# A change to a kernel

A Trainium2 kernel in Tile for eight cores. Each change is traced through the code before it is run; then its result is given, and at the end why.

## The inputs

From the reference program:

~~~python
kernel_name = 'mk_adaln_d2_jaxref_r8_11a483'
~~~

The reference program's inputs, by name, type and shape, before any split over the cores:

~~~text
L0_attn_inputs: bfloat16 [8, 1024, 128]
L0_attn_Wq: bfloat16 [128, 32]
L0_attn_Wk: bfloat16 [128, 32]
L0_attn_Wvdown: bfloat16 [128, 32]
L0_attn_Wvup: bfloat16 [32, 128]
L0_ffn_Wg: bfloat16 [128, 128]
L0_ffn_bg: bfloat16 [128]
L0_ffn_We: bfloat16 [8, 128, 128]
L0_ffn_be: bfloat16 [8, 128]
L0_c: bfloat16 [8, 128]
L0_wmod: bfloat16 [128, 768]
L1_attn_Wq: bfloat16 [128, 128]
L1_attn_Wk: bfloat16 [128, 128]
L1_attn_Wv: bfloat16 [128, 128]
L1_attn_Wout: bfloat16 [128, 128]
L1_attn_bout: bfloat16 [128]
L1_ffn_W1: bfloat16 [8, 512, 128]
L1_ffn_b1: bfloat16 [8, 512]
L1_ffn_W2: bfloat16 [8, 128, 512]
L1_ffn_b2: bfloat16 [8, 128]
L1_c: bfloat16 [8, 128]
L1_wmod: bfloat16 [128, 768]
~~~

## The kernel

This version passes the check below.

~~~python
import numpy as np
import concourse.bass as bass
import concourse.tile as tile
from concourse import mybir
F32 = mybir.dt.float32
BF = mybir.dt.bfloat16
F16 = mybir.dt.float16
U32 = mybir.dt.uint32
ALU = mybir.AluOpType
ACTF = mybir.ActivationFunctionType
AX = mybir.AxisListType
ALL8 = ("core_a", "core_b", "hbm")
NEG = -1e30
EPS = 1e-5
def input_shard_spec():
    return {
        "L0_attn_inputs": (ALL8, None, None),
        "L0_c": (ALL8, None),
        "L1_c": (ALL8, None),
        "L1_ffn_W1": (ALL8, None, None),
        "L1_ffn_b1": (ALL8, None),
        "L1_ffn_W2": (ALL8, None, None),
        "L1_ffn_b2": (ALL8, None),
    }
def _constants():
    ident = np.eye(128, dtype=np.float32)
    cmask = np.where(np.arange(128)[None, :] > np.arange(128)[:, None], NEG, 0.0).astype(np.float32)
    iota8 = np.tile(np.arange(8, dtype=np.float32), (128, 1))
    hm = (np.arange(128)[:, None] // 8 == np.arange(16)[None, :]).astype(np.float32)
    return np.concatenate([ident, cmask, iota8, hm], 1).astype(np.float32)
def kernel(tc, ins, outs):
    nc = tc.nc
    out = outs[0]
    V, S, P, T = nc.vector, nc.scalar, nc.gpsimd, nc.tensor
    consts_np = _constants()
    NC = consts_np.shape[1]
    ctab = nc.inline_tensor(consts_np)
    with (
        tc.sbuf_pool(name="w", bufs=1) as w,
        tc.sbuf_pool(name="big", bufs=1) as big,
        tc.sbuf_pool(name="wk", bufs=4) as wk,
        tc.sbuf_pool(name="pp", bufs=4) as pp,
        tc.psum_pool(name="ps", bufs=1) as ps,
    ):
        mode = {"start": True, "n": 0}
        def mt(dt=F32):
            cols = 512 if dt == F32 else 1024
            if mode["start"]:
                mode["n"] += 1
                if mode["n"] % 4:
                    return ps.tile([128, cols], dt, name="mx", tag="mx", bufs=6, offset=4096)
            return ps.tile([128, cols], dt, name="m", tag="m", bufs=2, offset=0)
        S.preload_act_table_set("natural_log_exp_and_others")
        x = big.tile([128, 8, 128], BF, name="x")
        cst = w.tile([128, NC], F32, name="cst")
        csil = w.tile([128, 2], BF, name="csil")
        wm = [w.tile([128, 768], BF, name=f"wm{i}") for i in range(2)]
        xin = ins["L0_attn_inputs"][0].rearrange("(c p) d -> p c d", p=128)
        nc.sync.dma_start(out=x[:, 0:4, :], in_=xin[:, 0:4, :])
        nc.scalar.dma_start(out=wm[0][:], in_=ins["L0_wmod"][:])
        nc.sync.dma_start(out=csil[:, 0:1], in_=ins["L0_c"][:].rearrange("a p -> p a"))
        nc.scalar.dma_start(out=cst[:], in_=ctab[:])
        nc.sync.dma_start(out=x[:, 4:8, :], in_=xin[:, 4:8, :])
        nc.sync.dma_start(out=csil[:, 1:2], in_=ins["L1_c"][:].rearrange("a p -> p a"))
        wq0 = w.tile([128, 96], BF, name="wq0")
        nc.gpsimd.dma_start(out=wq0[:, 0:32], in_=ins["L0_attn_Wq"][:])
        nc.gpsimd.dma_start(out=wq0[:, 32:64], in_=ins["L0_attn_Wk"][:])
        nc.gpsimd.dma_start(out=wq0[:, 64:96], in_=ins["L0_attn_Wvdown"][:])
        wvup = w.tile([32, 128], BF, name="wvup")
        nc.gpsimd.dma_start(out=wvup[:], in_=ins["L0_attn_Wvup"][:])
        wgb = w.tile([128, 128], BF, name="wgb")
        nc.sync.dma_start(out=wgb[:], in_=ins["L0_ffn_Wg"][:])
        we = w.tile([128, 8, 128], BF, name="we")
        nc.sync.dma_start(out=we[:], in_=ins["L0_ffn_We"][:].rearrange("e d f -> d e f"))
        bgp = w.tile([128, 128], BF, name="bgp")
        bep = w.tile([128, 128], BF, name="bep")
        P.memset(bgp[:], 0.0)
        P.memset(bep[:], 0.0)
        nc.gpsimd.dma_start(out=bgp[0:1, :], in_=ins["L0_ffn_bg"][:].rearrange("(a b) -> a b", a=1))
        nc.gpsimd.dma_start(out=bep[0:8, :], in_=ins["L0_ffn_be"][:])
        wl1 = w.tile([128, 4, 128], BF, name="wl1")
        for n, k in enumerate(("Wq", "Wk", "Wv", "Wout")):
            nc.sync.dma_start(out=wl1[:, n, :], in_=ins["L1_attn_" + k][:])
        nc.sync.dma_start(out=wm[1][:], in_=ins["L1_wmod"][:])
        bout = w.tile([128, 128], BF, name="bout")
        nc.sync.dma_start(out=bout[:], in_=ins["L1_attn_bout"][:].rearrange("(a b) -> a b", a=1).to_broadcast([128, 128]))
        b2b = w.tile([128, 128], BF, name="b2b")
        nc.sync.dma_start(out=b2b[:], in_=ins["L1_ffn_b2"][:].to_broadcast([128, 128]))
        w1 = w.tile([128, 4, 128], BF, name="w1")
        nc.sync.dma_start(out=w1[:], in_=ins["L1_ffn_W1"][0].rearrange("(n p) h -> p n h", p=128))
        w2 = w.tile([128, 512], BF, name="w2")
        nc.sync.dma_start(out=w2[:], in_=ins["L1_ffn_W2"][0])
        b1 = w.tile([128, 4], BF, name="b1")
        nc.sync.dma_start(out=b1[:], in_=ins["L1_ffn_b1"][:].rearrange("a (n p) -> p (a n)", p=128))
        identf = cst[:, 0:128]
        cmf = cst[:, 128:256]
        iota8 = cst[:, 256:264]
        hmf = cst[:, 264:280]
        identb = w.tile([128, 128], BF, name="identb")
        V.tensor_copy(identb[:], identf)
        identh = w.tile([128, 128], F16, name="identh")
        V.tensor_copy(identh[:], identf)
        cmb = w.tile([128, 128], BF, name="cmb")
        V.tensor_copy(cmb[:], cmf)
        onesb = w.tile([128, 128], BF, name="onesb")
        V.memset(onesb[:], 1.0)
        e0 = w.tile([128, 128], BF, name="e0")
        V.memset(e0[:], 0.0)
        V.memset(e0[0:1, :], 1.0)
        epst = w.tile([128, 1], F32, name="epst")
        V.memset(epst[:], EPS)
        mhalf = w.tile([128, 1], F32, name="mhalf")
        V.memset(mhalf[:], -0.5)
        m8p = w.tile([128, 4, 128], BF, name="m8p")
        P.memset(m8p[:], 0.0)
        def ln_stats(src, n, tag, act):
            mv = wk.tile([128, n, 2], F32, name="mv" + tag)
            for c in range(n):
                st = wk.tile([128, 6], F32, name="st" + tag)
                V.bn_stats(st[:], src(c))
                V.bn_aggr(mv[:, c, :], st[:])
            rs = wk.tile([128, n], F32, name="rs" + tag)
            if act:
                S.activation(rs[:], mv[:, :, 1], ACTF.Ln, bias=epst[:])
                S.activation(rs[:], rs[:], ACTF.Exp, scale=-0.5)
            else:
                P.tensor_scalar(rs[:], mv[:, :, 1], EPS, 1.0, op0=ALU.add, op1=ALU.mult)
                P.tensor_tensor(rs[:], rs[:], mhalf[:, 0:1].to_broadcast([128, n]), op=ALU.pow)
            return mv, rs
        sil = w.tile([128, 2], F32, name="sil")
        colm, gate = [], []
        def silu(l):
            sl = slice(l, l + 1)
            S.activation(sil[:, sl], csil[:, sl], ACTF.Exp, scale=-1.0)
            V.tensor_scalar(sil[:, sl], sil[:, sl], 1.0, None, op0=ALU.add)
            V.reciprocal(sil[:, sl], sil[:, sl])
            V.tensor_tensor(sil[:, sl], sil[:, sl], csil[:, sl], op=ALU.mult)
        def modulation(l):
            wmf = w.tile([128, 768], F32, name=f"wmf{l}")
            if l == 0:
                S.copy(wmf[:], wm[l][:])
            else:
                P.tensor_copy(wmf[:], wm[l][:])
            pm = mt()
            for n, k in enumerate((0, 1, 3, 4)):
                T.matmul(pm[:, n:n + 1], lhsT=wmf[:, 128 * k:128 * k + 128], rhs=sil[:, l:l + 1], start=True, stop=True)
            cm = w.tile([128, 4], F32, name=f"colm{l}")
            V.tensor_copy(cm[:, 0:4:2], pm[:, 0:4:2])
            V.tensor_scalar(cm[:, 1:4:2], pm[:, 1:4:2], 1.0, None, op0=ALU.add)
            colm.append(cm)
            silb = w.tile([128, 128], F32, name=f"silb{l}")
            V.tensor_copy(silb[:], sil[:, l:l + 1].to_broadcast([128, 128]))
            pg = mt()
            T.matmul(pg[:, 0:128], lhsT=silb[:], rhs=wmf[:, 256:384], start=True, stop=True)
            T.matmul(pg[:, 128:256], lhsT=silb[:], rhs=wmf[:, 640:768], start=True, stop=True)
            g = w.tile([128, 256], F32, name=f"gate{l}")
            sg = wk.tile([128, 256], F32, name="sg")
            V.tensor_scalar(sg[:], pg[:, 0:256], 0.0, 2.0, op0=ALU.is_ge, op1=ALU.mult)
            V.tensor_scalar(sg[:], sg[:], -1.0, None, op0=ALU.add)
            V.tensor_tensor(g[:], pg[:, 0:256], sg[:], op=ALU.mult)
            V.scalar_tensor_tensor(g[:], g[:], 0.25, sg[:], op0=ALU.max, op1=ALU.mult)
            gate.append(g)
        silu(0)
        modulation(0)
        wq3 = w.tile([128, 96], F32, name="wq3")
        wk3 = w.tile([128, 96], F32, name="wk3")
        P.tensor_copy(wq3[:].rearrange("p (r d) -> p r d", r=3), wq0[:, 0:32].rearrange("p (r d) -> p r d", r=1).to_broadcast([128, 3, 32]))
        P.tensor_copy(wk3[:].rearrange("p (r d) -> p r d", r=3), wq0[:, 32:64].rearrange("p (r d) -> p r d", r=1).to_broadcast([128, 3, 32]))
        pw0 = mt(BF)
        T.transpose(pw0[0:32, 0:128], wq0[:, 64:96], identb[:])
        wvdT = w.tile([32, 128], BF, name="wvdT")
        V.tensor_copy(wvdT[:], pw0[0:32, 0:128])
        pwc = mt()
        T.matmul(pwc[:, 0:128], lhsT=wvdT[:], rhs=wvup[:], start=True, stop=True)
        wc = w.tile([128, 128], F32, name="wc")
        V.tensor_tensor(wc[:], pwc[:, 0:128], gate[0][:, 0:128], op=ALU.mult)
        hT = big.tile([128, 1024], F32, name="hT")
        Qst = big.tile([96, 1024], BF, name="Qst")
        Kst = big.tile([96, 1024], BF, name="Kst")
        Vh = big.tile([128, 8, 128], BF, name="Vh")
        Vl = big.tile([128, 8, 128], BF, name="Vl")
        for half in range(2):
            sl = slice(512 * half, 512 * half + 512)
            mv, rs = ln_stats(lambda c: x[:, 4 * half + c, :], 4, "a", True)
            pt = mt()
            for cc in range(4):
                c = half * 4 + cc
                xn = wk.tile([128, 128], F32, name="xn")
                (V if cc % 2 else P).tensor_scalar(xn[:], x[:, c, :], mv[:, cc, 0:1], rs[:, cc:cc + 1], op0=ALU.subtract, op1=ALU.mult)
                T.transpose(pt[:, 128 * cc:128 * cc + 128], xn[:], identf)
            S.activation(hT[:, sl], pt[:], ACTF.Identity, scale=colm[0][:, 1:2], bias=colm[0][:, 0:1])
            pq = mt()
            T.matmul(pq[0:96, :], lhsT=wq3[:], rhs=hT[:, sl], start=True, stop=True)
            S.copy(Qst[:, sl], pq[0:96, :])
            V.tensor_tensor(Qst[32:64, sl], pq[32:64, :], Qst[32:64, sl], op=ALU.subtract)
            pk = mt()
            T.matmul(pk[0:96, :], lhsT=wk3[:], rhs=hT[:, sl], start=True, stop=True)
            S.copy(Kst[:, sl], pk[0:96, :])
            V.tensor_tensor(Kst[64:96, sl], pk[64:96, :], Kst[64:96, sl], op=ALU.subtract)
            pv = mt()
            for cc in range(4):
                T.matmul(pv[:, 128 * cc:128 * cc + 128], lhsT=hT[:, 512 * half + 128 * cc:512 * half + 128 * cc + 128], rhs=wc[:], start=True, stop=True)
            vhs = Vh[:, 4 * half:4 * half + 4, :].rearrange("p a b -> p (a b)")
            S.copy(vhs, pv[:])
            V.tensor_tensor(Vl[:, 4 * half:4 * half + 4, :].rearrange("p a b -> p (a b)"), pv[:], vhs, op=ALU.subtract)
        U = w.tile([128, 7, 128], F32, name="U")
        Ub = w.tile([128, 7, 128], BF, name="Ub")
        P.tensor_copy(U[:, 6, :], Vh[:, 7, :])
        for i in range(5, -1, -1):
            P.tensor_tensor(U[:, i, :], U[:, i + 1, :], Vh[:, i + 1, :], op=ALU.add)
        P.tensor_copy(Ub[:], U[:])
        vrb = w.tile([128, 7, 128], F32, name="vrb")
        for a, b in ((0, 4), (4, 7)):
            pr = mt()
            T.matmul(pr[:, 0:128 * (b - a)], lhsT=onesb[:], rhs=Ub[:, a:b, :].rearrange("p a b -> p (a b)"), start=True, stop=True)
            S.copy(vrb[:, a:b, :].rearrange("p a b -> p (a b)"), pr[:, 0:128 * (b - a)])
        wgf = w.tile([128, 128], F32, name="wgf")
        P.tensor_copy(wgf[:], wgb[:])
        silu(1)
        modulation(1)
        hm = w.tile([128, 16, 128], BF, name="hm")
        P.tensor_copy(hm[:], hmf.rearrange("p (a b) -> p a b", b=1).to_broadcast([128, 16, 128]))
        wT = w.tile([128, 4, 128], BF, name="wT")
        pw = mt(BF)
        for n in range(4):
            T.transpose(pw[:, 128 * n:128 * n + 128], wl1[:, n, :], identb[:])
        V.tensor_copy(wT[:, 0:3, :], pw[:, 0:384].rearrange("p (a b) -> p a b", a=3))
        V.tensor_tensor(wT[:, 3, :], pw[:, 384:512], gate[1][:, 0:128], op=ALU.mult)
        boutg = w.tile([128, 128], F32, name="boutg")
        P.tensor_tensor(boutg[:], bout[:], gate[1][:, 0:128], op=ALU.mult)
        def ffn_weights():
            pw2 = mt(BF)
            for n in range(4):
                T.transpose(pw2[:, 128 * n:128 * n + 128], w2[:, 128 * n:128 * n + 128], identb[:])
            w2T = w.tile([128, 512], BF, name="w2T")
            V.tensor_copy(w2T[:], pw2[:, 0:512])
            pf = mt()
            for n in range(4):
                T.matmul(pf[:, 0:128], lhsT=w1[:, n, :], rhs=w2T[:, 128 * n:128 * n + 128], start=n == 0, stop=n == 3)
            wf = w.tile([128, 128], BF, name="wf")
            V.tensor_tensor(wf[:], pf[:, 0:128], gate[1][:, 128:256], op=ALU.mult)
            b1b = w.tile([128, 4, 128], BF, name="b1b")
            P.tensor_copy(b1b[:], b1[:].rearrange("p (a b) -> p a b", b=1).to_broadcast([128, 4, 128]))
            pb = mt()
            for n in range(4):
                T.matmul(pb[:, 0:128], lhsT=b1b[:, n, :], rhs=w2T[:, 128 * n:128 * n + 128], start=n == 0, stop=n == 3)
            bff = w.tile([128, 128], F32, name="bff")
            V.tensor_tensor(bff[:], pb[:, 0:128], b2b[:], op=ALU.add)
            P.tensor_tensor(bff[:], bff[:], gate[1][:, 128:256], op=ALU.mult)
            return wf, bff
        SC = float(32 ** -0.5)
        x2 = big.tile([128, 8, 128], F32, name="x2")
        x2b = big.tile([128, 8, 128], F32, name="x2b")
        QT = big.tile([128, 16, 1024], BF, name="QT")
        KT = big.tile([128, 1024], BF, name="KT")
        V1 = big.tile([128, 8, 16, 9], BF, name="V1")
        P.memset(V1[:], 1.0)
        def l0_chunk(i, early):
            def evac(o_, i_):
                if early:
                    S.copy(o_, i_)
                else:
                    V.tensor_copy(o_, i_)
            def evac_mod(o_, i_, sc, bi):
                if early:
                    S.activation(o_, i_, ACTF.Identity, scale=sc, bias=bi)
                else:
                    V.tensor_scalar(o_, i_, sc, bi, op0=ALU.mult, op1=ALU.add)
            qs = slice(128 * i, 128 * i + 128)
            W = 128 * (i + 1)
            S2 = wk.tile([128, 1024], F32, name="S2", bufs=3)
            m = wk.tile([128, 2], F32, name="mx")
            npc = (W + 511) // 512
            for pc in range(npc):
                w0, w1_ = 512 * pc, min(W, 512 * pc + 512)
                n = w1_ - w0
                pS = mt()
                last = pc == npc - 1
                T.matmul(pS[:, 0:n], lhsT=Qst[:, qs], rhs=Kst[:, w0:w1_], start=True, stop=not last)
                if last:
                    T.matmul(pS[:, n - 128:n], lhsT=identb[:], rhs=cmb[:], start=False, stop=True)
                tz = wk.tile([128, 512], BF, name="tz")
                V.tensor_scalar(tz[:, 0:n], pS[:, 0:n], 0.0, NEG, op0=ALU.is_equal, op1=ALU.mult)
                V.tensor_tensor_reduce(S2[:, w0:w1_], in0=pS[:, 0:n], in1=tz[:, 0:n], scale=1.0,
                                       scalar=(-3e38 if pc == 0 else m[:, 0:1]), op0=ALU.add, op1=ALU.max,
                                       accum_out=m[:, pc:pc + 1])
            mx = m[:, npc - 1:npc]
            nm = wk.tile([128, 1], F32, name="nm")
            P.tensor_scalar(nm[:], mx, -SC, 0.0, op0=ALU.mult, op1=ALU.add)
            l = wk.tile([128, 1], F32, name="l")
            Pr = wk.tile([128, 1024], F16, name="Pr", bufs=3)
            S.activation(Pr[:, 0:W], S2[:, 0:W], ACTF.Exp, scale=SC, bias=nm[:], accum_out=l[:])
            f = wk.tile([128, 1], F32, name="f")
            P.tensor_scalar(f[:], mx, -1e29, 1.0, op0=ALU.is_lt, op1=ALU.mult)
            if i < 7:
                l2 = wk.tile([128, 1], F32, name="l2")
                P.tensor_scalar(l2[:], f[:], float(1024 - W), l[:], op0=ALU.mult, op1=ALU.add)
                l = l2
            pt = mt(F16)
            for b in range(i + 1):
                T.transpose(pt[:, 128 * b:128 * b + 128], Pr[:, 128 * b:128 * b + 128], identh[:])
            PT = wk.tile([128, 1024], F16, name="PT", bufs=3)
            evac(PT[:, 0:W], pt[:, 0:W])
            pa = mt()
            for b in range(i + 1):
                T.matmul(pa[:, 0:128], lhsT=PT[:, 128 * b:128 * b + 128], rhs=Vh[:, b, :], start=b == 0, stop=False)
                T.matmul(pa[:, 0:128], lhsT=PT[:, 128 * b:128 * b + 128], rhs=Vl[:, b, :], start=False, stop=b == i)
            rl = wk.tile([128, 1], F32, name="rl")
            V.reciprocal(rl[:], l[:])
            x1 = wk.tile([128, 128], F32, name="x1")
            if i < 7:
                A = wk.tile([128, 128], F32, name="A")
                V.scalar_tensor_tensor(A[:], vrb[:, i, :], f[:], pa[:, 0:128], op0=ALU.mult, op1=ALU.add)
                V.scalar_tensor_tensor(x1[:], A[:], rl[:], x[:, i, :], op0=ALU.mult, op1=ALU.add)
            else:
                V.scalar_tensor_tensor(x1[:], pa[:, 0:128], rl[:], x[:, i, :], op0=ALU.mult, op1=ALU.add)
            mv, rs = ln_stats(lambda c: x1[:], 1, "b", early)
            xn = wk.tile([128, 128], F32, name="xn2")
            P.tensor_scalar(xn[:], x1[:], mv[:, 0, 0:1], rs[:], op0=ALU.subtract, op1=ALU.mult)
            pt = mt()
            T.transpose(pt[:, 0:128], xn[:], identf)
            h2 = wk.tile([128, 128], F32, name="h2")
            evac_mod(h2[:], pt[:, 0:128], colm[0][:, 3:4], colm[0][:, 2:3])
            h2b = wk.tile([128, 128], BF, name="h2b")
            P.tensor_copy(h2b[:], h2[:])
            pl = mt()
            T.matmul(pl[:, 0:128], lhsT=h2[:], rhs=wgf[:], start=True, stop=False)
            T.matmul(pl[:, 0:128], lhsT=e0[:], rhs=bgp[:], start=False, stop=True)
            mx8 = wk.tile([128, 8], F32, name="mx8")
            V.max(mx8[:], pl[:, 0:128])
            ix8 = wk.tile([128, 8], U32, name="ix8")
            V.max_index(ix8[:], mx8[:], pl[:, 0:128])
            ng = wk.tile([128, 1], F32, name="ng")
            P.tensor_scalar(ng[:], mx8[:, 0:1], -1.0, 0.0, op0=ALU.mult, op1=ALU.add)
            je = wk.tile([128, 128], F32, name="je")
            pz = wk.tile([128, 1], F32, name="pz")
            S.activation(je[:], pl[:, 0:128], ACTF.Exp, bias=ng[:], accum_out=pz[:])
            pr_ = wk.tile([128, 1], F32, name="pr_")
            V.reciprocal(pr_[:], pz[:])
            V.tensor_single_scalar(ix8[:, 0:1], ix8[:, 0:1], 7, op=ALU.bitwise_and)
            ixf = wk.tile([128, 1], F32, name="ixf")
            V.tensor_copy(ixf[:], ix8[:, 0:1])
            m8 = wk.tile([128, 8], F32, name="m8")
            V.tensor_scalar(m8[:], iota8, ixf[:], pr_[:], op0=ALU.is_equal, op1=ALU.mult)
            mp = m8p[:, i % 4, :]
            P.tensor_copy(mp[:, 0:8], m8[:])
            pmt = mt(BF)
            T.transpose(pmt[:, 0:128], mp, identb[:])
            m8T = wk.tile([128, 128], BF, name="m8T")
            evac(m8T[:], pmt[:, 0:128])
            gm = wk.tile([128, 8, 128], BF, name="gm")
            for hf in range(2):
                pg = mt()
                T.matmul(pg[:], lhsT=h2b[:], rhs=we[:, 4 * hf:4 * hf + 4, :].rearrange("p a b -> p (a b)"), start=True, stop=True)
                V.tensor_tensor(gm[:, 4 * hf:4 * hf + 4, :], pg[:].rearrange("p (a b) -> p a b", a=4),
                                m8[:, 4 * hf:4 * hf + 4].rearrange("p (a b) -> p a b", b=1).to_broadcast([128, 4, 128]),
                                op=ALU.mult)
            py = mt()
            for e in range(8):
                T.matmul(py[:, 0:128], lhsT=identb[:], rhs=gm[:, e, :], start=e == 0, stop=False)
            T.matmul(py[:, 0:128], lhsT=m8T[:], rhs=bep[:], start=False, stop=True)
            yg = wk.tile([128, 128], F32, name="yg")
            V.scalar_tensor_tensor(yg[:], py[:, 0:128], 0.0, gate[0][:, 128:256], op0=ALU.max, op1=ALU.mult)
            P.tensor_tensor(x2[:, i, :], yg[:], x1[:], op=ALU.add)
            P.tensor_tensor(x2b[:, i, :], x2[:, i, :], boutg[:], op=ALU.add)
            mv, rs = ln_stats(lambda c: x2[:, i, :], 1, "c", early)
            xb = wk.tile([128, 128], BF, name="xb")
            P.tensor_scalar(xb[:], x2[:, i, :], mv[:, 0, 0:1], rs[:], op0=ALU.subtract, op1=ALU.mult)
            ptb = mt(BF)
            T.transpose(ptb[:, 0:128], xb[:], identb[:])
            hb = wk.tile([128, 128], BF, name="hb")
            evac_mod(hb[:], ptb[:, 0:128], colm[1][:, 1:2], colm[1][:, 0:1])
            pqk = mt()
            T.matmul(pqk[:, 0:128], lhsT=wT[:, 0, :], rhs=hb[:], start=True, stop=True)
            T.matmul(pqk[:, 128:256], lhsT=wT[:, 1, :], rhs=hb[:], start=True, stop=True)
            T.matmul(pqk[:, 256:384], lhsT=hb[:], rhs=wT[:, 2, :], start=True, stop=True)
            qb = wk.tile([128, 128], BF, name="qb")
            evac(qb[:], pqk[:, 0:128])
            evac(KT[:, qs], pqk[:, 128:256])
            evac(V1[:, i, :, 0:8], pqk[:, 256:384].rearrange("p (h d) -> p h d", h=16))
            V.tensor_tensor(QT[:, :, qs], qb[:].rearrange("p (a b) -> p a b", a=1).to_broadcast([128, 16, 128]), hm[:], op=ALU.mult)
        for i in range(4):
            l0_chunk(i, True)
        mode["start"] = False
        for i in range(4, 8):
            l0_chunk(i, False)
        wf, bff = ffn_weights()
        SC1 = float(8 ** -0.5)
        mine = big.tile([128, 8, 128], BF, name="mine")
        def exps(pS):
            Pt = pp.tile([128, 1024], BF, name="Pt")
            S.activation(Pt[:], pS[:], ACTF.Exp, scale=SC1)
            return Pt
        def tail(i, acc, co, last):
            a3 = acc[:, co:co + 144].rearrange("p (h d) -> p h d", h=16)
            r16 = wk.tile([128, 16], F32, name="r16")
            V.reciprocal(r16[:], a3[:, :, 8])
            an = wk.tile([128, 16, 8], BF, name="an")
            V.tensor_tensor(an[:], a3[:, :, 0:8], r16[:].rearrange("p (a b) -> p a b", b=1).to_broadcast([128, 16, 8]), op=ALU.mult)
            pt = mt(BF)
            T.transpose(pt[:, 0:128], an[:].rearrange("p a b -> p (a b)"), identb[:])
            aT = wk.tile([128, 128], BF, name="aT")
            V.tensor_copy(aT[:], pt[:, 0:128])
            py = mt()
            T.matmul(py[:, 0:128], lhsT=aT[:], rhs=wT[:, 3, :], start=True, stop=True)
            x3 = wk.tile([128, 128], F32, name="x3")
            V.tensor_tensor(x3[:], py[:, 0:128], x2b[:, i, :], op=ALU.add)
            mv, rs = ln_stats(lambda c: x3[:], 1, "d", last)
            x3b = wk.tile([128, 128], F32, name="x3b")
            P.tensor_tensor(x3b[:], x3[:], bff[:], op=ALU.add)
            xb = wk.tile([128, 128], BF, name="xb2")
            V.tensor_scalar(xb[:], x3[:], mv[:, 0, 0:1], rs[:], op0=ALU.subtract, op1=ALU.mult)
            ptb = mt(BF)
            T.transpose(ptb[:, 0:128], xb[:], identb[:])
            hb = wk.tile([128, 128], BF, name="hb2")
            V.tensor_scalar(hb[:], ptb[:, 0:128], colm[1][:, 3:4], colm[1][:, 2:3], op0=ALU.mult, op1=ALU.add)
            pz_ = mt()
            T.matmul(pz_[:, 0:128], lhsT=hb[:], rhs=wf[:], start=True, stop=True)
            V.tensor_tensor(mine[:, i, :], pz_[:, 0:128], x3b[:], op=ALU.add)
        def gather(c0, c1):
            n = c1 - c0
            ev = big.tile([128, 8, n * 128], BF, name=f"every{c0}")
            mh = mine[:, c0:c1, :].rearrange("p a b -> p (a b)")
            with tc.collective(replica_groups=[list(range(8))], shared_outs=[ev[:]], sems=1) as cc:
                (recv,) = cc.sems
                inc = cc.remote_dma_broadcast_einops(ev[:], mh, remote_sem=recv, repeat="R p f -> S p R f")
                cc.wait_inc(recv, inc, acquire=[ev[:]])
            for c in range(n):
                nc.sync.dma_start(out=out[:, 128 * (c0 + c):128 * (c0 + c) + 128, :].rearrange("r p d -> p r d"),
                                  in_=ev[:, :, 128 * c:128 * c + 128])
        accs = [ps.tile([128, 512], F32, name="acc", tag="acc", bufs=2, offset=12288) for _ in range(2)]
        prev = None
        def pv0(t):
            kc, h0, Pt = t
            for jj in range(2):
                h = h0 + jj
                for qc in range(4):
                    co = (qc % 2) * 144 + 9 * h
                    T.matmul(accs[qc // 2][:, co:co + 9], lhsT=Pt[:, 512 * jj + 128 * qc:512 * jj + 128 * qc + 128],
                             rhs=V1[:, kc, h, :], start=(kc == 0 and h == 0 and qc % 2 == 0), stop=(kc == 7),
                             skip_group_check=True)
        for kc in range(8):
            for h0 in range(0, 16, 2):
                pS = ps.tile([128, 1024], F32, name="pS", tag="S", bufs=2, offset=4096)
                for jj in range(2):
                    T.matmul(pS[:, 512 * jj:512 * jj + 512], lhsT=KT[:, 128 * kc:128 * kc + 128],
                             rhs=QT[:, h0 + jj, 0:512], start=True, stop=True)
                Pt = exps(pS)
                if prev is not None:
                    pv0(prev)
                prev = (kc, h0, Pt)
        pv0(prev)
        for c in range(4):
            tail(c, accs[c // 2], (c % 2) * 144, False)
        gather(0, 4)
        prev = None
        def pv1(t):
            kc, h0, Pt, acc = t
            for jj in range(8):
                h = h0 + jj
                T.matmul(acc[:, 9 * h:9 * h + 9], lhsT=Pt[:, 128 * jj:128 * jj + 128], rhs=V1[:, kc, h, :],
                         start=(kc == 0 and h == 0), stop=(kc == 7), skip_group_check=True)
        for qc in range(4, 8):
            acc = ps.tile([128, 512], F32, name="acc", tag="acc", bufs=2, offset=12288)
            for kc in range(8):
                for h0 in (0, 8):
                    pS = ps.tile([128, 1024], F32, name="pS", tag="S", bufs=2, offset=4096)
                    for jj in range(2):
                        T.matmul(pS[:, 512 * jj:512 * jj + 512], lhsT=KT[:, 128 * kc:128 * kc + 128],
                                 rhs=QT[:, h0 + 4 * jj:h0 + 4 * jj + 4, 128 * qc:128 * qc + 128], start=True, stop=True)
                    Pt = exps(pS)
                    if prev is not None:
                        pv1(prev)
                    prev = (kc, h0, Pt, acc)
            pv1(prev)
            prev = None
            tail(qc, acc, 0, qc == 7)
            gather(qc, qc + 1)
~~~

## The check

Each version is built for the chip and then run in the instruction-level simulator with its race detector on. The run must end, and the outputs must be finite and agree with the reference within bounds. A version can fail by a data race, a semaphore race, a deadlock, NaN or inf, wrong values, a read of memory that it has not written, or a refusal by the build. The simulator fills memory that was never written with NaN and refuses most reads of bytes that still belong to an earlier tile. Tile gives a tile its slot at its first write; tiles of one tag take their slots in the order in which the code first writes them, while other ready work may be reordered; a deadlock over slots is found when the kernel is built.

## Change 1, to the kernel above

~~~diff
--- before.py
+++ after.py
@@ -51,6 +51,13 @@
                     return ps.tile([128, cols], dt, name="mx", tag="mx", bufs=6, offset=4096)
             return ps.tile([128, cols], dt, name="m", tag="m", bufs=2, offset=0)
         S.preload_act_table_set("natural_log_exp_and_others")
+        wz = w.tile([128, 512], BF, name="wz")
+        V.memset(wz[:], 0.0)
+        def warm(n):
+            pz0 = mt()
+            for _ in range(n):
+                T.matmul(pz0[:], lhsT=wz[:, 0:128], rhs=wz[:], start=True, stop=True)
+        warm(11)
         x = big.tile([128, 8, 128], BF, name="x")
         cst = w.tile([128, NC], F32, name="cst")
         csil = w.tile([128, 2], BF, name="csil")
@@ -128,6 +135,7 @@
                 P.tensor_tensor(rs[:], rs[:], mhalf[:, 0:1].to_broadcast([128, n]), op=ALU.pow)
             return mv, rs
         sil = w.tile([128, 2], F32, name="sil")
+        sils = w.tile([128, 2, 2], BF, name="sils")
         colm, gate = [], []
         def silu(l):
             sl = slice(l, l + 1)
@@ -135,24 +143,23 @@
             V.tensor_scalar(sil[:, sl], sil[:, sl], 1.0, None, op0=ALU.add)
             V.reciprocal(sil[:, sl], sil[:, sl])
             V.tensor_tensor(sil[:, sl], sil[:, sl], csil[:, sl], op=ALU.mult)
+            V.tensor_copy(sils[:, l, 0:1], sil[:, sl])
+            V.tensor_tensor(sils[:, l, 1:2], sil[:, sl], sils[:, l, 0:1], op=ALU.subtract)
         def modulation(l):
-            wmf = w.tile([128, 768], F32, name=f"wmf{l}")
-            if l == 0:
-                S.copy(wmf[:], wm[l][:])
-            else:
-                P.tensor_copy(wmf[:], wm[l][:])
             pm = mt()
             for n, k in enumerate((0, 1, 3, 4)):
-                T.matmul(pm[:, n:n + 1], lhsT=wmf[:, 128 * k:128 * k + 128], rhs=sil[:, l:l + 1], start=True, stop=True)
+                for j in range(2):
+                    T.matmul(pm[:, n:n + 1], lhsT=wm[l][:, 128 * k:128 * k + 128], rhs=sils[:, l, j:j + 1], start=j == 0, stop=j == 1)
             cm = w.tile([128, 4], F32, name=f"colm{l}")
             V.tensor_copy(cm[:, 0:4:2], pm[:, 0:4:2])
             V.tensor_scalar(cm[:, 1:4:2], pm[:, 1:4:2], 1.0, None, op0=ALU.add)
             colm.append(cm)
-            silb = w.tile([128, 128], F32, name=f"silb{l}")
-            V.tensor_copy(silb[:], sil[:, l:l + 1].to_broadcast([128, 128]))
+            silb = w.tile([128, 2, 128], BF, name=f"silb{l}")
+            P.tensor_copy(silb[:], sils[:, l, :].rearrange("p (a b) -> p a b", b=1).to_broadcast([128, 2, 128]))
             pg = mt()
-            T.matmul(pg[:, 0:128], lhsT=silb[:], rhs=wmf[:, 256:384], start=True, stop=True)
-            T.matmul(pg[:, 128:256], lhsT=silb[:], rhs=wmf[:, 640:768], start=True, stop=True)
+            for n, k in enumerate((2, 5)):
+                for j in range(2):
+                    T.matmul(pg[:, 128 * n:128 * n + 128], lhsT=silb[:, j, :], rhs=wm[l][:, 128 * k:128 * k + 128], start=j == 0, stop=j == 1)
             g = w.tile([128, 256], F32, name=f"gate{l}")
             sg = wk.tile([128, 256], F32, name="sg")
             V.tensor_scalar(sg[:], pg[:, 0:256], 0.0, 2.0, op0=ALU.is_ge, op1=ALU.mult)
@@ -179,14 +186,14 @@
         Kst = big.tile([96, 1024], BF, name="Kst")
         Vh = big.tile([128, 8, 128], BF, name="Vh")
         Vl = big.tile([128, 8, 128], BF, name="Vl")
-        for half in range(2):
+        def proj_qk(half):
             sl = slice(512 * half, 512 * half + 512)
             mv, rs = ln_stats(lambda c: x[:, 4 * half + c, :], 4, "a", True)
             pt = mt()
             for cc in range(4):
                 c = half * 4 + cc
                 xn = wk.tile([128, 128], F32, name="xn")
-                (V if cc % 2 else P).tensor_scalar(xn[:], x[:, c, :], mv[:, cc, 0:1], rs[:, cc:cc + 1], op0=ALU.subtract, op1=ALU.mult)
+                V.tensor_scalar(xn[:], x[:, c, :], mv[:, cc, 0:1], rs[:, cc:cc + 1], op0=ALU.subtract, op1=ALU.mult)
                 T.transpose(pt[:, 128 * cc:128 * cc + 128], xn[:], identf)
             S.activation(hT[:, sl], pt[:], ACTF.Identity, scale=colm[0][:, 1:2], bias=colm[0][:, 0:1])
             pq = mt()
@@ -197,37 +204,42 @@
             T.matmul(pk[0:96, :], lhsT=wk3[:], rhs=hT[:, sl], start=True, stop=True)
             S.copy(Kst[:, sl], pk[0:96, :])
             V.tensor_tensor(Kst[64:96, sl], pk[64:96, :], Kst[64:96, sl], op=ALU.subtract)
+        def proj_v(half):
             pv = mt()
             for cc in range(4):
                 T.matmul(pv[:, 128 * cc:128 * cc + 128], lhsT=hT[:, 512 * half + 128 * cc:512 * half + 128 * cc + 128], rhs=wc[:], start=True, stop=True)
             vhs = Vh[:, 4 * half:4 * half + 4, :].rearrange("p a b -> p (a b)")
             S.copy(vhs, pv[:])
             V.tensor_tensor(Vl[:, 4 * half:4 * half + 4, :].rearrange("p a b -> p (a b)"), pv[:], vhs, op=ALU.subtract)
-        U = w.tile([128, 7, 128], F32, name="U")
-        Ub = w.tile([128, 7, 128], BF, name="Ub")
-        P.tensor_copy(U[:, 6, :], Vh[:, 7, :])
-        for i in range(5, -1, -1):
-            P.tensor_tensor(U[:, i, :], U[:, i + 1, :], Vh[:, i + 1, :], op=ALU.add)
-        P.tensor_copy(Ub[:], U[:])
         vrb = w.tile([128, 7, 128], F32, name="vrb")
-        for a, b in ((0, 4), (4, 7)):
+        def v_sums():
             pr = mt()
-            T.matmul(pr[:, 0:128 * (b - a)], lhsT=onesb[:], rhs=Ub[:, a:b, :].rearrange("p a b -> p (a b)"), start=True, stop=True)
-            S.copy(vrb[:, a:b, :].rearrange("p a b -> p (a b)"), pr[:, 0:128 * (b - a)])
+            for b in range(1, 8):
+                T.matmul(pr[:, 0:128], lhsT=onesb[:], rhs=Vh[:, b, :], start=b == 1, stop=b == 7)
+            V.tensor_copy(vrb[:, 0, :], pr[:, 0:128])
+            cs = w.tile([128, 7, 128], F32, name="cs")
+            for a, b in ((1, 4), (4, 7)):
+                pr = mt()
+                T.matmul(pr[:, 0:128 * (b - a)], lhsT=onesb[:], rhs=Vh[:, a:b, :].rearrange("p a b -> p (a b)"), start=True, stop=True)
+                S.copy(cs[:, a:b, :].rearrange("p a b -> p (a b)"), pr[:, 0:128 * (b - a)])
+            for i in range(1, 7):
+                P.tensor_tensor(vrb[:, i, :], vrb[:, i - 1, :], cs[:, i, :], op=ALU.subtract)
+        proj_qk(0)
         wgf = w.tile([128, 128], F32, name="wgf")
         P.tensor_copy(wgf[:], wgb[:])
-        silu(1)
-        modulation(1)
         hm = w.tile([128, 16, 128], BF, name="hm")
-        P.tensor_copy(hm[:], hmf.rearrange("p (a b) -> p a b", b=1).to_broadcast([128, 16, 128]))
         wT = w.tile([128, 4, 128], BF, name="wT")
-        pw = mt(BF)
-        for n in range(4):
-            T.transpose(pw[:, 128 * n:128 * n + 128], wl1[:, n, :], identb[:])
-        V.tensor_copy(wT[:, 0:3, :], pw[:, 0:384].rearrange("p (a b) -> p a b", a=3))
-        V.tensor_tensor(wT[:, 3, :], pw[:, 384:512], gate[1][:, 0:128], op=ALU.mult)
         boutg = w.tile([128, 128], F32, name="boutg")
-        P.tensor_tensor(boutg[:], bout[:], gate[1][:, 0:128], op=ALU.mult)
+        def l1_weights():
+            silu(1)
+            modulation(1)
+            P.tensor_copy(hm[:], hmf.rearrange("p (a b) -> p a b", b=1).to_broadcast([128, 16, 128]))
+            pw = mt(BF)
+            for n in range(4):
+                T.transpose(pw[:, 128 * n:128 * n + 128], wl1[:, n, :], identb[:])
+            V.tensor_copy(wT[:, 0:3, :], pw[:, 0:384].rearrange("p (a b) -> p a b", a=3))
+            V.tensor_tensor(wT[:, 3, :], pw[:, 384:512], gate[1][:, 0:128], op=ALU.mult)
+            P.tensor_tensor(boutg[:], bout[:], gate[1][:, 0:128], op=ALU.mult)
         def ffn_weights():
             pw2 = mt(BF)
             for n in range(4):
@@ -284,9 +296,10 @@
                 V.tensor_tensor_reduce(S2[:, w0:w1_], in0=pS[:, 0:n], in1=tz[:, 0:n], scale=1.0,
                                        scalar=(-3e38 if pc == 0 else m[:, 0:1]), op0=ALU.add, op1=ALU.max,
                                        accum_out=m[:, pc:pc + 1])
+            yield
             mx = m[:, npc - 1:npc]
             nm = wk.tile([128, 1], F32, name="nm")
-            P.tensor_scalar(nm[:], mx, -SC, 0.0, op0=ALU.mult, op1=ALU.add)
+            V.tensor_scalar(nm[:], mx, -SC, 0.0, op0=ALU.mult, op1=ALU.add)
             l = wk.tile([128, 1], F32, name="l")
             Pr = wk.tile([128, 1024], F16, name="Pr", bufs=3)
             S.activation(Pr[:, 0:W], S2[:, 0:W], ACTF.Exp, scale=SC, bias=nm[:], accum_out=l[:])
@@ -296,11 +309,13 @@
                 l2 = wk.tile([128, 1], F32, name="l2")
                 P.tensor_scalar(l2[:], f[:], float(1024 - W), l[:], op0=ALU.mult, op1=ALU.add)
                 l = l2
+            yield
             pt = mt(F16)
             for b in range(i + 1):
                 T.transpose(pt[:, 128 * b:128 * b + 128], Pr[:, 128 * b:128 * b + 128], identh[:])
             PT = wk.tile([128, 1024], F16, name="PT", bufs=3)
             evac(PT[:, 0:W], pt[:, 0:W])
+            yield
             pa = mt()
             for b in range(i + 1):
                 T.matmul(pa[:, 0:128], lhsT=PT[:, 128 * b:128 * b + 128], rhs=Vh[:, b, :], start=b == 0, stop=False)
@@ -314,15 +329,17 @@
                 V.scalar_tensor_tensor(x1[:], A[:], rl[:], x[:, i, :], op0=ALU.mult, op1=ALU.add)
             else:
                 V.scalar_tensor_tensor(x1[:], pa[:, 0:128], rl[:], x[:, i, :], op0=ALU.mult, op1=ALU.add)
+            yield
             mv, rs = ln_stats(lambda c: x1[:], 1, "b", early)
             xn = wk.tile([128, 128], F32, name="xn2")
-            P.tensor_scalar(xn[:], x1[:], mv[:, 0, 0:1], rs[:], op0=ALU.subtract, op1=ALU.mult)
+            V.tensor_scalar(xn[:], x1[:], mv[:, 0, 0:1], rs[:], op0=ALU.subtract, op1=ALU.mult)
             pt = mt()
             T.transpose(pt[:, 0:128], xn[:], identf)
             h2 = wk.tile([128, 128], F32, name="h2")
             evac_mod(h2[:], pt[:, 0:128], colm[0][:, 3:4], colm[0][:, 2:3])
             h2b = wk.tile([128, 128], BF, name="h2b")
             P.tensor_copy(h2b[:], h2[:])
+            yield
             pl = mt()
             T.matmul(pl[:, 0:128], lhsT=h2[:], rhs=wgf[:], start=True, stop=False)
             T.matmul(pl[:, 0:128], lhsT=e0[:], rhs=bgp[:], start=False, stop=True)
@@ -331,7 +348,7 @@
             ix8 = wk.tile([128, 8], U32, name="ix8")
             V.max_index(ix8[:], mx8[:], pl[:, 0:128])
             ng = wk.tile([128, 1], F32, name="ng")
-            P.tensor_scalar(ng[:], mx8[:, 0:1], -1.0, 0.0, op0=ALU.mult, op1=ALU.add)
+            V.tensor_scalar(ng[:], mx8[:, 0:1], -1.0, 0.0, op0=ALU.mult, op1=ALU.add)
             je = wk.tile([128, 128], F32, name="je")
             pz = wk.tile([128, 1], F32, name="pz")
             S.activation(je[:], pl[:, 0:128], ACTF.Exp, bias=ng[:], accum_out=pz[:])
@@ -342,6 +359,7 @@
             V.tensor_copy(ixf[:], ix8[:, 0:1])
             m8 = wk.tile([128, 8], F32, name="m8")
             V.tensor_scalar(m8[:], iota8, ixf[:], pr_[:], op0=ALU.is_equal, op1=ALU.mult)
+            yield
             mp = m8p[:, i % 4, :]
             P.tensor_copy(mp[:, 0:8], m8[:])
             pmt = mt(BF)
@@ -355,21 +373,24 @@
                 V.tensor_tensor(gm[:, 4 * hf:4 * hf + 4, :], pg[:].rearrange("p (a b) -> p a b", a=4),
                                 m8[:, 4 * hf:4 * hf + 4].rearrange("p (a b) -> p a b", b=1).to_broadcast([128, 4, 128]),
                                 op=ALU.mult)
+            yield
             py = mt()
             for e in range(8):
                 T.matmul(py[:, 0:128], lhsT=identb[:], rhs=gm[:, e, :], start=e == 0, stop=False)
             T.matmul(py[:, 0:128], lhsT=m8T[:], rhs=bep[:], start=False, stop=True)
             yg = wk.tile([128, 128], F32, name="yg")
             V.scalar_tensor_tensor(yg[:], py[:, 0:128], 0.0, gate[0][:, 128:256], op0=ALU.max, op1=ALU.mult)
-            P.tensor_tensor(x2[:, i, :], yg[:], x1[:], op=ALU.add)
+            V.tensor_tensor(x2[:, i, :], yg[:], x1[:], op=ALU.add)
             P.tensor_tensor(x2b[:, i, :], x2[:, i, :], boutg[:], op=ALU.add)
+            yield
             mv, rs = ln_stats(lambda c: x2[:, i, :], 1, "c", early)
             xb = wk.tile([128, 128], BF, name="xb")
-            P.tensor_scalar(xb[:], x2[:, i, :], mv[:, 0, 0:1], rs[:], op0=ALU.subtract, op1=ALU.mult)
+            V.tensor_scalar(xb[:], x2[:, i, :], mv[:, 0, 0:1], rs[:], op0=ALU.subtract, op1=ALU.mult)
             ptb = mt(BF)
             T.transpose(ptb[:, 0:128], xb[:], identb[:])
             hb = wk.tile([128, 128], BF, name="hb")
             evac_mod(hb[:], ptb[:, 0:128], colm[1][:, 1:2], colm[1][:, 0:1])
+            yield
             pqk = mt()
             T.matmul(pqk[:, 0:128], lhsT=wT[:, 0, :], rhs=hb[:], start=True, stop=True)
             T.matmul(pqk[:, 128:256], lhsT=wT[:, 1, :], rhs=hb[:], start=True, stop=True)
@@ -378,13 +399,9 @@
             evac(qb[:], pqk[:, 0:128])
             evac(KT[:, qs], pqk[:, 128:256])
             evac(V1[:, i, :, 0:8], pqk[:, 256:384].rearrange("p (h d) -> p h d", h=16))
-            V.tensor_tensor(QT[:, :, qs], qb[:].rearrange("p (a b) -> p a b", a=1).to_broadcast([128, 16, 128]), hm[:], op=ALU.mult)
-        for i in range(4):
-            l0_chunk(i, True)
-        mode["start"] = False
-        for i in range(4, 8):
-            l0_chunk(i, False)
-        wf, bff = ffn_weights()
+            for eng, h0 in ((V, 0), (P, 10)):
+                h1 = 10 if h0 == 0 else 16
+                eng.tensor_tensor(QT[:, h0:h1, qs], qb[:].rearrange("p (a b) -> p a b", a=1).to_broadcast([128, h1 - h0, 128]), hm[:, h0:h1, :], op=ALU.mult)
         SC1 = float(8 ** -0.5)
         mine = big.tile([128, 8, 128], BF, name="mine")
         def exps(pS):
@@ -428,51 +445,85 @@
             for c in range(n):
                 nc.sync.dma_start(out=out[:, 128 * (c0 + c):128 * (c0 + c) + 128, :].rearrange("r p d -> p r d"),
                                   in_=ev[:, :, 128 * c:128 * c + 128])
-        accs = [ps.tile([128, 512], F32, name="acc", tag="acc", bufs=2, offset=12288) for _ in range(2)]
-        prev = None
-        def pv0(t):
-            kc, h0, Pt = t
-            for jj in range(2):
-                h = h0 + jj
-                for qc in range(4):
-                    co = (qc % 2) * 144 + 9 * h
-                    T.matmul(accs[qc // 2][:, co:co + 9], lhsT=Pt[:, 512 * jj + 128 * qc:512 * jj + 128 * qc + 128],
-                             rhs=V1[:, kc, h, :], start=(kc == 0 and h == 0 and qc % 2 == 0), stop=(kc == 7),
-                             skip_group_check=True)
-        for kc in range(8):
-            for h0 in range(0, 16, 2):
-                pS = ps.tile([128, 1024], F32, name="pS", tag="S", bufs=2, offset=4096)
-                for jj in range(2):
-                    T.matmul(pS[:, 512 * jj:512 * jj + 512], lhsT=KT[:, 128 * kc:128 * kc + 128],
-                             rhs=QT[:, h0 + jj, 0:512], start=True, stop=True)
-                Pt = exps(pS)
-                if prev is not None:
-                    pv0(prev)
-                prev = (kc, h0, Pt)
-        pv0(prev)
-        for c in range(4):
-            tail(c, accs[c // 2], (c % 2) * 144, False)
-        gather(0, 4)
-        prev = None
-        def pv1(t):
-            kc, h0, Pt, acc = t
+        accs = {}
+        pend = []
+        done = {}
+        def pv(t):
+            qc, kc, h0, Pt = t
+            acc, co, first = accs[qc]
             for jj in range(8):
                 h = h0 + jj
-                T.matmul(acc[:, 9 * h:9 * h + 9], lhsT=Pt[:, 128 * jj:128 * jj + 128], rhs=V1[:, kc, h, :],
-                         start=(kc == 0 and h == 0), stop=(kc == 7), skip_group_check=True)
-        for qc in range(4, 8):
+                st = accs["fresh"].pop(id(acc), False)
+                T.matmul(acc[:, co + 9 * h:co + 9 * h + 9], lhsT=Pt[:, 128 * jj:128 * jj + 128], rhs=V1[:, kc, h, :],
+                         start=st, stop=done[qc] == 15 and jj == 7, skip_group_check=True)
+            done[qc] += 1
+            if done[qc] == 16:
+                finish_chunk(qc)
+        accs["fresh"] = {}
+        def finish_chunk(qc):
+            tail(qc, accs[qc][0], accs[qc][1], qc == 7)
+            if qc in (2, 5):
+                gather(qc - 2, qc + 1)
+            elif qc > 5:
+                gather(qc, qc + 1)
+        def open_acc(qcs):
             acc = ps.tile([128, 512], F32, name="acc", tag="acc", bufs=2, offset=12288)
-            for kc in range(8):
-                for h0 in (0, 8):
-                    pS = ps.tile([128, 1024], F32, name="pS", tag="S", bufs=2, offset=4096)
-                    for jj in range(2):
-                        T.matmul(pS[:, 512 * jj:512 * jj + 512], lhsT=KT[:, 128 * kc:128 * kc + 128],
-                                 rhs=QT[:, h0 + 4 * jj:h0 + 4 * jj + 4, 128 * qc:128 * qc + 128], start=True, stop=True)
-                    Pt = exps(pS)
-                    if prev is not None:
-                        pv1(prev)
-                    prev = (kc, h0, Pt, acc)
-            pv1(prev)
-            prev = None
-            tail(qc, acc, 0, qc == 7)
-            gather(qc, qc + 1)
+            accs["fresh"][id(acc)] = True
+            for n, qc in enumerate(qcs):
+                accs[qc] = (acc, 144 * n, n == 0)
+                done[qc] = 0
+        def unit(u):
+            qc, kc, h0 = u
+            pS = ps.tile([128, 1024], F32, name="pS", tag="S", bufs=2, offset=4096)
+            for jj in range(2):
+                T.matmul(pS[:, 512 * jj:512 * jj + 512], lhsT=KT[:, 128 * kc:128 * kc + 128],
+                         rhs=QT[:, h0 + 4 * jj:h0 + 4 * jj + 4, 128 * qc:128 * qc + 128], start=True, stop=True)
+            Pt = exps(pS)
+            pend.append((qc, kc, h0, Pt))
+            if len(pend) > 2:
+                pv(pend.pop(0))
+        queue = []
+        def arrive(t):
+            if t < 6:
+                pairs = [(q, t) for q in range(t)] + [(t, k) for k in range(t + 1)]
+            elif t == 7:
+                pairs = [(q, k) for q in range(6) for k in (6, 7)]
+                pairs += [(q, k) for q in (6, 7) for k in range(8)]
+            else:
+                pairs = []
+            queue.extend((q, k, h0) for q, k in pairs for h0 in (0, 8))
+        def drain(n):
+            while n and queue:
+                u = queue.pop(0)
+                if u == (0, 0, 0):
+                    open_acc((0, 1, 2))
+                if u == (3, 3, 0) or (u[0] == 3 and 3 not in accs):
+                    open_acc((3, 4, 5))
+                if u[0] in (6, 7) and u[0] not in accs:
+                    open_acc((u[0],))
+                unit(u)
+                n -= 1
+        gens = {i: l0_chunk(i, i < 3) for i in range(8)}
+        NST, D = 10, 3
+        for step in range(D * 7 + NST):
+            for i in range(8):
+                if 0 <= step - D * i < NST:
+                    next(gens[i], None)
+                    if step - D * i == NST - 1:
+                        arrive(i)
+            if step == 0:
+                proj_qk(1)
+            elif step == 1:
+                proj_v(0)
+                proj_v(1)
+                v_sums()
+            elif step == 3:
+                l1_weights()
+            elif step == NST - 1:
+                mode["start"] = False
+            if step >= NST - 1:
+                drain(3)
+        wf, bff = ffn_weights()
+        drain(10 ** 6)
+        while pend:
+            pv(pend.pop(0))
~~~

### Trace

1. Hunks in order.
 - `wz`, `warm(11)`: one `mt()` tile and eleven matmuls whose result is not read.
 - `sils`: a BF high/low split of `sil`. `modulation` drops `wmf` and uses `wm[l]` directly; `silb` becomes [128,2,128] BF.
 - `proj_qk`/`proj_v`/`v_sums`/`l1_weights`: former straight code turned into functions; `U`, `Ub` go, `cs` comes.
 - `l0_chunk` becomes a generator with nine `yield`s; several P ops move to V; the `QT` write is split between V (heads 0–9) and P (10–15).
 - The two attention loops give way to `open_acc`, `unit`, `pv`, `finish_chunk`, `arrive`, `drain`, driven by a 31-step loop. Tag "acc" (2 slots at 12288), tag "S" (2 slots at 4096) and `pp` (4 slots) are used.
 - `gather` is now called for (0,3), (3,6), (6,7), (7,8).

2. Warm-up. `V.memset(wz[:], 0.0)` writes `wz` before the matmuls read it. `pz0[:]` is [128,512] F32, one bank; each matmul has `start=True`. Nothing reads the bank, and its slot frees after the last matmul. No stale data arises.

3. Modulation. Are the operands legal? `lhsT` and `rhs` are now both BF, output F32 in PSUM. For each column `n`, j=0 has start and j=1 follows at once without it, so no other column's start intervenes between the two. The Trainium skill's PSUM page says a start clears the bank's written bits but not its data; finished columns therefore keep their values. `sils[:, l, :]` is written by the end of `silu(l)`, before both reads. P's `silb` copy is SBUF to SBUF. Closed.

4. SBUF space. `wmf` was 3072 bytes twice, `U` 3584, `Ub` 1792; added are `wz` 1024, `cs` 3584 and 8 bytes of `sils`. `silb` stays at 512 bytes. The `every` tiles are 6144+6144+2048+2048, as against 8192+4×2048 before: equal. Net use falls.

5. Generator order. Nine yields make ten stages, 0 to 9, and `NST` is 10; the tenth `next(gens[i], None)` ends the body. Chunk 0 stage 0 (step 0) reads `Qst`, `Kst` from `proj_qk(0)`, already written. Stage 3 (step 3) reads `Vh`, `Vl`, `vrb`, written in step 1. Stage 7 (step 7) reads `boutg`, and stages 8–9 read `colm[1]`, `wT`, `hm`, all from `l1_weights` in step 3. Chunk 4 starts at step 12, well after `proj_qk(1)` at step 0. Every read has its writer earlier.

6. Do interleaved chunks run out of `wk` slots? Chunk i ends at step 3i+9. With four slots, chunk i+4 reuses a tag no earlier than 3i+12. For the three-slot tags, `S2` lives stages 0–1, `Pr` 1–2, `PT` 2–3, so chunk i+3, nine steps later, is clear as well. No `mt` tile crosses a yield: `pa`, `pl`, `pmt`, `pg`, `py`, `ptb`, `pqk` are each consumed in their own stage. No cycle appears there.

7. `v_sums`. `vrb[0]` is the sum of blocks 1–7; `vrb[i] = vrb[i-1] - cs[i]`, with `cs[1..6]` written by the two pieces (1,4) and (4,7). Index 0 of `cs` is not read. Closed.

8. Could `tail` run before `wf, bff` exist? The queue gains 2, 6, 10, 14, 18, 22 units at steps 9, 12, 15, 18, 21, 24, and at most three leave per step. After step 29 there are 72−56+3=19 left or so; counting exactly: 0 left after 14, then 1 after 17, 6 after 20, 15 after 23, 37−18=19 after 29. Step 30 drains three more. No chunk can reach 16 units before `arrive(7)`'s entries, which sit behind these. `tail` comes after `ffn_weights()`.

9. `open_acc`. (0,0,0) opens one tile for chunks 0–2, columns 0–431 of 512. The only start is the tile's first matmul; later regions find clear bits and overwrite. Sound.

10. Now `if u == (3, 3, 0) or (u[0] == 3 and 3 not in accs): open_acc((3, 4, 5))`. Can both halves fire, at different units? `arrive(3)` queues pairs (0,3),(1,3),(2,3),(3,0),(3,1),(3,2),(3,3). At (3,0,0), `3 not in accs`, so a tile A is opened and `done[3]=0`. Units (3,0,0), (3,0,8), (3,1,0), (3,1,8) reach `pv` with a lag of two, so by the time (3,2,8) has been issued, A holds four units and `done[3]` is 4. `pend` holds (3,2,0) and (3,2,8).

11. Next comes u = (3,3,0). The left half is true whatever `accs` holds, so `open_acc((3, 4, 5))` runs again: a new tile B, `accs[3] = (B, 0, True)`, `done[3] = 0`. The two pending units look up `accs[qc]` in `pv` and go to B. A's four units of partial sums are abandoned. A's last accessor has been issued, so B can take A's slot; no deadlock follows.

12. Count chunk 3 afterwards: kc 2..7, two units each, is 12. `if done[qc] == 16` never holds for qc 3. Thus `finish_chunk(3)` and `tail(3, ...)` are never emitted. Chunks 4 and 5 had no units before the reset and reach 16.

13. Who else writes `mine[:, 3, :]`? Only `V.tensor_tensor(mine[:, i, :], ...)` in `tail`. So it has no writer. `finish_chunk(5)` calls `gather(3, 6)`, whose `mh = mine[:, 3:6, :]` is the broadcast source. The tile is the sole one of its tag in `big`, so columns 384–511 of `mine` are unwritten when sent, and the result goes to `out` rows 384–511.

14. Remaining places. Chunks 6 and 7 open new acc tiles; the slots come from the tile of 0–2 after `tail(2)` and from B after `tail(5)`, both issued earlier than the first writes. `pend` needs three `Pt` slots of four. `stop` marks only the last matmul, and the skill states that the last flag has no observable effect on the hardware.

15. Weighing. The double opening is fixed by the Python loop and holds on every schedule: chunk 3 gets no tail, and the broadcast reads a quarter-kilobyte per partition that was never written. No earlier deadlock, race or refusal was found. If the source read itself is not stopped, the NaN fill would reach the output, so E is the near neighbour; the first event is the read of unwritten memory. The forecast is G.

Verdict before the run: it reads memory that it has not written, or goes out of bounds (chance of passing: 3 in 100).

### Result

The version read memory that it had not written, or went out of bounds.

~~~text
concourse.bass_interp.WorkerFailure: Worker process crashed during simulation: 2 (exit code 1), 3 (exit code 1), 4 (exit code 1), 5 (exit code 1), 6 (exit code 1), 7 (exit code 1), 8 (exit code 1)
Worker 2 raised RuntimeError: Attempt to read data for sbuf tensor mine_285 (id: 67) accessed memory that's partially uninitialized
(The other workers' errors are in this exception's `raised`, and on stderr.)
~~~

## Trying a fix

Steps 10 to 13 found it: the partially uninitialized `mine_285` of worker 2 is `mine`, whose chunk 3 gets no tail after the second opening at (3,3,0). A repair must open that tile once; the condition's left half goes. The other openings fire once.

~~~diff
--- before.py
+++ after.py
@@ -498,5 +498,5 @@
                 if u == (0, 0, 0):
                     open_acc((0, 1, 2))
-                if u == (3, 3, 0) or (u[0] == 3 and 3 not in accs):
+                if u[0] == 3 and 3 not in accs:
                     open_acc((3, 4, 5))
                 if u[0] in (6, 7) and u[0] not in accs:
~~~

Chunk 3 keeps one tile and its count reaches 16, so its tail writes `mine[:, 3, :]` before chunk 5 triggers `gather(3, 6)`. Only four acc tiles are opened; those of chunks 6 and 7 follow the tails of chunks 2 and 5. No space is added. The remaining risk is a fault in the later collectives, or wrong values that the stopped read hid; both look small. Chance of passing: 90 in 100.

The patched version passed the check.

The run confirms that opening the tile for chunks 3–5 once lets the whole kernel pass, the gathers of chunks 3–5, 6 and 7 included; the patched version was not run on a chip. The patch cures the fault and gives up nothing of the change: the queue, the shared tile and the lag in `pend` all stay. It does not prove each hunk alone.

## Why change 1 failed

The rule that decides the case comes from the code: `tail` is emitted only when `done[qc]` equals 16, and `open_acc` sets that count back to 0, so no chunk may be opened again once one of its units has reached `pv`. Chunks 4 and 5 were opened twice as well, but at a count of 0, and still reach 16. Before the change no count stood between the matmuls and the tail: the straight loops called `tail` for every chunk, after its last matmul, on a tile opened once.

The output on a chip would be wrong as well (not run): the code never emits chunk 3's tail, so leftover bytes would be sent to `out` rows 384–511.

The trace in hindsight. Steps 10 to 13 decided it, and they hold. Recounted: 72 units queued up to `arrive(5)`, 53 issued by step 29, 19 left; 256 unwritten bytes per partition. The message settles step 15's doubt over whether the read itself is stopped: it is. It also fits step 11, since a program was built and ran. The pass of the patched version bears out that no second fault hid behind the first.

To carry over. When straight loops become a queue that opens an accumulator on a condition and finishes a chunk on a count, run the open condition over every queued unit: a second opening that resets a count already above 0 leaves the finish, and the write it holds, unissued.
